# A change to a kernel

A Trainium2 kernel in raw Bass. Each change is traced through the code before it is run; then its result is given, and at the end why.

## The inputs

From the reference program:

~~~python
kernel_name = 'mk_conv_seq_d1_conv_nhwc768_a81cee'
_drawn_inputs = setup_inputs
def setup_inputs(seed: int = 0):
    np.random.seed(seed)
    _w = jnp.asarray
    def _rec_inputs():
        import jax
        import jax.numpy as jnp
        _gk = jax.random.key(seed)
        x = -4.65e-05 + 0.9999 * jax.random.normal(jax.random.fold_in(_gk, 1), (4, 128, 128, 768), jnp.float32)
        return x
    x = _rec_inputs()
    def _L0_conv_setup():
        import jax, jax.numpy as jnp
        import numpy as np
        B, H, W, C = (4, 128, 128, 768)
        NUM_BLOCKS = 8
        BLOCK = C // NUM_BLOCKS
        HSF = 1
        SCALE = 0.02
        LAMBD = 0.01
        HARD_FRAC = 1.0
        def softshrink(v, lambd):
            return jnp.where(v > lambd, v - lambd, jnp.where(v < -lambd, v + lambd, 0.0))
        key = jax.random.key(seed)
        ks = jax.random.split(key, 5)
        return {'x': jax.random.normal(ks[0], (B, H, W, C), dtype=jnp.float32), 'w1': SCALE * jax.random.normal(ks[1], (2, NUM_BLOCKS, BLOCK, BLOCK * HSF), dtype=jnp.float32), 'b1': SCALE * jax.random.normal(ks[2], (2, NUM_BLOCKS, BLOCK * HSF), dtype=jnp.float32), 'w2': SCALE * jax.random.normal(ks[3], (2, NUM_BLOCKS, BLOCK * HSF, BLOCK), dtype=jnp.float32), 'b2': SCALE * jax.random.normal(ks[4], (2, NUM_BLOCKS, BLOCK), dtype=jnp.float32)}
    _L0_conv_all = _L0_conv_setup()
    _L0_conv_in = {k: v for k, v in _L0_conv_all.items() if k in ('w1', 'b1', 'w2', 'b2', )}
    del _L0_conv_all
    return {
        "x": x,
        "L0_conv_w1": _L0_conv_in["w1"],
        "L0_conv_b1": _L0_conv_in["b1"],
        "L0_conv_w2": _L0_conv_in["w2"],
        "L0_conv_b2": _L0_conv_in["b2"],
    }
def setup_inputs(seed=0):
    import zlib
    import numpy as np
    out = dict(_drawn_inputs(seed))
    spreads = {}
    factors = {'L0_conv_b1': 8.0}
    for name, (base, spread) in spreads.items():
        noise = np.random.default_rng([zlib.crc32(name.encode()), seed]).standard_normal(out[name].shape)
        drawn = base * np.exp(spread * noise) if base else spread * noise
        out[name] = jnp.asarray(drawn.astype(out[name].dtype))
    for name, factor in factors.items():
        out[name] = (out[name] * factor).astype(out[name].dtype)
    return out
~~~

## The kernel

This version passes the check below. Parts that the changes do not touch are left out, as marked.

~~~python
from contextlib import ExitStack
import concourse.bass as bass
from concourse import mybir
ACT = mybir.ActivationFunctionType
ALU = mybir.AluOpType
F32 = mybir.dt.float32
F32R = mybir.dt.float32r
B, H, W, C = 4, 128, 128, 768
NB = 8
CB = C // NB
LAMBD = 0.01
HC = H // 2 + 1
HS = H // 2 - 1
HALF = 64
KW = W // 2 + 1
PAIRS = 2
STEPS = B * NB // PAIRS
BIG = 128
SMALL = 2 * CB - BIG
CUT = BIG - CB
CG = 4
LINE_SIZES = [CG] * 22 + [3, 2, 2, 1]
LINE_GROUPS = [(sum(LINE_SIZES[:i]), n) for i, n in enumerate(LINE_SIZES)]
NG = len(LINE_GROUPS)
assert sum(LINE_SIZES) == CB and NG % 2 == 0
RING = 5
def packer_a(g):
    return "act" if g < RING + 2 or g % 3 != 1 else "dve"
def mover(stage, g):
    if stage == 0:
        return "act" if g < 4 or g % 4 == 2 else "dve"
    return "dve" if g >= 21 and g % 2 else "act"
def upto(owner, g, who):
    return sum(owner(i) == who for i in range(g + 1))
PACKED_A = {who: upto(packer_a, NG - 1, who) for who in ("act", "dve")}
MOVED = {who: [upto(lambda g, s=s: mover(s, g), NG - 1, who) for s in (0, 1)] for who in ("act", "dve")}
GROUP_PAIRS = [[(k, 64 - k) for k in ks] for ks in
               [(1, 2, 3, 4), (0, 5, 6, 7)] + [range(k, k + 4) for k in range(8, 28, 4)] + [(28, 29), (30, 31)]]
GROUP_PAIRS.append([(32, None)])
NU = len(GROUP_PAIRS)
EDGES = 1
PARTS = [(u, h) for u in range(NU) for h in range(-(-len(GROUP_PAIRS[u]) // 2))]
NP = len(PARTS)
EARLY = RING * CG
FOLD_ROWS = 10
FOLDS = -(-HALF // FOLD_ROWS)
FOLD_IN = {1: (0, 1), 2: (2,), 3: (3,), 4: (4,), 5: (5,), 6: (6,)}
HG = 5
NF = HC // HG
AREA = 60 * H + 28 * CB
FIRST_LINES = 22
STORE_AFTER = (1, 3, 5, 7, 9, 11, 12)
LOAD_ROWS = 16
PIECES = HALF // LOAD_ROWS
STORE_OF_PIECE = (1, 3, 5, 6)
LOAD_AFTER = {2: 0, 4: 1, 6: 2}
COLS = {}
_at = 0
for _name, _n in (("fwd_w", W), ("fwd_w_odd", W), ("fwd_h", H), ("inv_h", H), ("inv_w_even", HALF), ("inv_w_odd", HALF),
                  ("merge_even", H), ("merge_odd", H)):
    COLS[_name] = (_at, _at + _n)
    _at += _n
TABLE = _at
FWD = 2 * W
MIX = {}
_at = 0
for _name, _n in (("w1_small_small", 2 * SMALL), ("w1_big", 2 * CB), ("w2_big", 2 * CB), ("w1_small_big", BIG),
                  ("w2_small", 2 * CB), ("b1", 2), ("b2", 2 * CB)):
    MIX[_name] = (_at, _at + _n)
    _at += _n
MIXED = _at
def transform_table():
    import numpy as np
    def cos(a, b):
        k = np.outer(a, b) % 128
        v = np.cos(2 * np.pi * k / 128)
        v[(k == 32) | (k == 96)] = 0.0
        return v
    def sin(a, b):
        return cos(a, b) * 0 + np.where(np.outer(a, b) % 64 == 0, 0.0, np.sin(2 * np.pi * (np.outer(a, b) % 128) / 128))
    n = np.concatenate([np.arange(0, 128, 2), np.arange(1, 128, 2)])
    kw = np.arange(1, 64)
    slot_kw = np.concatenate([np.arange(1, 32), [32], 64 - np.arange(1, 32)])
    kh = np.concatenate([np.arange(0, 65), -np.arange(1, 64)])
    fwd_w = np.zeros((128, 128))
    fwd_w[:, 0] = 1.0
    fwd_w[:, 1] = 1.0 - 2.0 * (n % 2)
    fwd_w[:, 2::2] = cos(n, slot_kw)
    fwd_w[:, 3::2] = -sin(n, slot_kw)
    fwd_w_odd = np.zeros((128, 128))
    fwd_w_odd[:, 0:2] = -fwd_w[:, 0:2]
    fwd_w_odd[:, 2::2] = fwd_w[:, 3::2]
    fwd_w_odd[:, 3::2] = -fwd_w[:, 2::2]
    half = np.arange(0, 65)
    fwd_h = np.zeros((128, 128))
    fwd_h[0:63] = cos(kw, kh)
    fwd_h[63] = 0.5 - (kh % 2)
    fwd_h[64:127] = sin(kw[::-1], kh)
    fwd_h[127] = 0.5
    inv_h = np.concatenate([cos(kh, half), sin(kh, kw)], 1)
    k = np.arange(1, 32)
    even, odd = n[:64], n[64:]
    inv_even, inv_odd = np.zeros((128, 64)), np.zeros((128, 64))
    for t, w in (("even", even), ("odd", odd)):
        c, d = 2.0 * cos(k, w), 2.0 * sin(k, w)
        c32, d32 = 2.0 * cos([32], w)[0], 2.0 * sin([32], w)[0]
        if t == "even":
            inv_even[0], inv_even[1:32], inv_even[32], inv_even[33:64] = 1.0, c, c32, -d
            inv_odd[64], inv_odd[65:96], inv_odd[96], inv_odd[97:128] = -1.0, -c, -c32, -d
        else:
            inv_even[64], inv_even[65:96], inv_even[96], inv_even[97:128] = 1.0, -d, -d32, c
            inv_odd[0], inv_odd[1:32], inv_odd[32], inv_odd[33:64] = -1.0, -d, -d32, -c
    flip = (kh[:, None] == -kh[None, :]) | ((kh[:, None] + kh[None, :]) == 128)
    eye = np.eye(128)
    merge_even = (eye + flip) / 2
    merge_odd = (eye - flip) / 2
    return np.concatenate([fwd_w / 128, fwd_w_odd / 128, fwd_h, inv_h, inv_even / 128, inv_odd / 128,
                           merge_even, merge_odd], 1).astype(np.float32)
def mixing_layout(w1, b1, w2, b2):
    import numpy as np
    w1, b1, w2, b2 = (np.asarray(a, dtype=np.float32) for a in (w1, b1, w2, b2))
    out = np.zeros((NB, 128, MIXED), np.float32)
    def part(name):
        a, b = MIX[name]
        return out[:, :, a:b]
    for name, w in (("w1_big", w1), ("w2_big", w2)):
        o = part(name)
        o[:, 0:CB, 0:CB], o[:, 0:CB, CB:] = w[0], w[1]
        o[:, CB:, 0:CB], o[:, CB:, CB:] = w[1][:, 0:CUT], w[0][:, 0:CUT]
    for lo in (0, SMALL):
        rows = slice(lo, lo + SMALL)
        o = part("w1_small_big")
        o[:, rows, 0:CB], o[:, rows, CB:] = w1[1][:, CUT:], w1[0][:, CUT:, 0:CUT]
        o = part("w2_small")
        o[:, rows, 0:CB], o[:, rows, CB:] = w2[1][:, CUT:], w2[0][:, CUT:]
        part("w1_small_small")[:, rows, rows] = w1[0][:, CUT:, CUT:]
        part("b1")[:, rows, 1] = b1[1][:, CUT:]
    part("b1")[:, 0:CB, 0], part("b1")[:, CB:, 0] = b1[0], b1[1][:, 0:CUT]
    part("b2")[:] = np.concatenate([b2[0], b2[1]], 1)[:, None, :]
    return out
def build(nc, x, mix, table, out):
    with ExitStack() as ctx:
        def sb(name, shape, dt=F32):
            return ctx.enter_context(nc.sbuf_tensor(name, shape, dt))
        def sem(name):
            return ctx.enter_context(nc.semaphore(name))
        def base():
            return -(-nc.sbuf_base // 32) * 32
        def over(name, shape, dt, at, words):
            return nc.alloc_sbuf_tensor_at(name, shape, dt, offset=at + 4 * words)
        area = base()
        sb("area", [128, AREA])
        zbig = [over(f"zbig{j}", [128, 8 * H], F32, area, 8 * H * j) for j in range(2)]
        zhi = over("zhi", [128, 8 * H], F32R, area, 16 * H)
        zlo = over("zlo", [128, 8 * H], F32R, area, 24 * H)
        zsmall_hi = [over(f"zsmall_hi{j}", [128, 4 * H], F32R, area, (32 + 4 * j) * H) for j in range(2)]
        zsmall_lo = [over(f"zsmall_lo{j}", [128, 4 * H], F32R, area, (40 + 4 * j) * H) for j in range(2)]
        hbig = over("hbig", [128, 8 * H], F32, area, 48 * H)
        hsmall = over("hsmall", [128, 4 * H], F32, area, 56 * H)
        biased = [over(f"biased{j}", [128, 8 * CB], F32, area, 60 * H + 8 * CB * j) for j in range(2)]
        clamped = over("clamped", [128, 8 * CB], F32, area, 60 * H + 16 * CB)
        edge = over("edge", [128, 2, 2 * CB], F32, area, 60 * H + 24 * CB)
        ucopy = [over(f"ucopy{g}", [128, HG, CB], F32, area, AREA - (NF - g) * HG * CB) for g in range(NF)]
        tab = sb("tab", [128, TABLE])
        xs = [sb(f"x{p}", [W, H, CB]) for p in range(PAIRS)]
        ydg = sb("ydg", [128, 128, CB])
        yedge = sb("yedge", [128, 4, CB])
        row0 = sb("row0", [128, CB])
        wts = sb("wts", [128, MIXED])
        w1hi = sb("w1hi", [128, 3 * BIG], F32R)
        w1lo = sb("w1lo", [128, 3 * BIG], F32R)
        rings = sb("rings", [128, RING * CG, 128])
        ring = [rings[:, j * CG:(j + 1) * CG, :] for j in range(RING)]
        ps = ctx.enter_context(nc.psum_tensor("ps", [128, 8, 512], F32))
        fwd_loaded = sem("fwd_loaded")
        table_loaded = sem("table_loaded")
        cleared = sem("cleared")
        x_loaded = [[sem(f"x_loaded{p}_{i}") for i in range(PIECES)] for p in range(PAIRS)]
        stored = [[sem(f"stored{p}_{i}") for i in range(PIECES)] for p in range(PAIRS)]
        weights_loaded = sem("weights_loaded")
        signs_set = sem("signs_set")
        row0_done = sem("row0_done")
        row0_copied = sem("row0_copied")
        row0_moved = sem("row0_moved")
        pair_sums = sem("pair_sums")
        pairs_folded = sem("pairs_folded")
        line_packed_act = sem("line_packed_act")
        line_packed_dve = sem("line_packed_dve")
        line_done = sem("line_done")
        line_act = sem("line_act")
        line_dve = sem("line_dve")
        edges_copied = sem("edges_copied")
        zbig_done = sem("zbig_done")
        zsmall_done = sem("zsmall_done")
        zbig_ready = sem("zbig_ready")
        zsmall_hi_ready = sem("zsmall_hi_ready")
        zsmall_ready = sem("zsmall_ready")
        small_mixed = sem("small_mixed")
        big_mixed = sem("big_mixed")
        w1hi_ready = sem("w1hi_ready")
        w1lo_ready = sem("w1lo_ready")
# ... lines 202 to 220 left out
        v_done = sem("v_done")
        uv_ready = sem("uv_ready")
        y_plus = sem("y_plus")
        batch_ready = [sem(f"batch_ready{i}") for i in range(len(STORE_AFTER))]
        line_pack_sems = {"act": line_packed_act, "dve": line_packed_dve}
        line_sems = {"act": line_act, "dve": line_dve}
        def mat(name):
            a, b = COLS[name]
            return tab[:, a:b]
        def w1_parts(t):
            return t[:, 0:BIG], t[:, BIG:2 * BIG], t[:, 2 * BIG:3 * BIG]
        def w1_sources():
            a, b = MIX["w1_small_small"][0], MIX["w1_small_big"][0]
            return (wts[:, a:a + 2 * BIG], slice(0, 2 * BIG)), (wts[:, b:b + BIG], slice(2 * BIG, 3 * BIG))
        def mix_part(name):
            a, b = MIX[name]
            return wts[:, a:b]
        Z_BANK, BIG_BANK, SMALL_BANK, OUT_BANK = 0, 1, 3, 4
        E_BANK = OUT_BANK + 1
        ROW0_BANK = 2
        FIRST_BANK = 5
        def line_bank(stage, g):
            return (g + FIRST_BANK) % 8 if stage == 0 else g % 8
        def row_bank(g):
            return 2 * ((g + 1) % 4)
        def lines_before(q, stage, g):
            return 2 * NG * q + stage * NG + g
        def moved_count(q, stage, g, who):
            return sum(MOVED[who]) * q + (MOVED[who][0] if stage else 0) + upto(lambda i: mover(stage, i), g, who)
        def wait_moved(engine, q, stage, g):
            who = mover(stage, g)
            engine.wait_ge(line_sems[who], moved_count(q, stage, g, who))
        def batch_of(g):
            return next(i for i, last in enumerate(STORE_AFTER) if g <= last)
        def batch_part(g):
            return 2 if g == NF - 1 else 1
        def wait_batch(engine, q, g):
            engine.wait_ge(batch_ready[batch_of(g)], 2 * q + 4)
        def line_moves(stage, g):
            c, n = LINE_GROUPS[g]
            rows = 127 if stage == 0 else 128
            return (ydg[0:rows, :, c:c + n],
                    ps[0:rows, line_bank(stage, g), 0:n * 128].rearrange("p (c k) -> p k c", c=n))
        def fold_rows(i):
            return max(FOLD_ROWS * i, 1), min(FOLD_ROWS * i + FOLD_ROWS, HALF)
        def line_pack_moves(p, g):
            c, n = LINE_GROUPS[g]
            return ring[g % RING][:, 0:n, 0:127], xs[p][:, 1:128, c:c + n].rearrange("p h c -> p c h")
        def mirror_sums(slots, to, a, b):
            x, y = (ydg[:, o + 2 * a:o + 2 * b, slots].rearrange("p (k r) c -> p k r c", r=2) for o in (0, HALF))
            to = to.rearrange("p c (t m) -> p m t c", t=2)
            return (to[:, a:b], x, y), (to[:, 32 + a:32 + b, ::-1, :], x, y)
        def plain_slots(slots, to):
            return (to.rearrange("p c (t i m) -> p c i t m", t=2, i=2)[:, :, :, :, 0],
                    ydg[:, :, slots].rearrange("p (i s) c -> p c i s", i=2)[:, :, :, 0:2])
        def group_slots(g):
            c, n = LINE_GROUPS[g]
            return slice(c, c + n), ring[g % RING][:, 0:n, :]
        def spectrum(kw):
            if kw in (0, KW - 1):
                return yedge, (0 if kw == 0 else 2)
            return ydg, 2 * kw if kw < 32 else HALF + 2 * (64 - kw) * (kw > 32)
        def evens(u):
            return [a for a, _ in GROUP_PAIRS[u]]
        def odds(u):
            return [b for _, b in GROUP_PAIRS[u] if b is not None]
        def part_pairs(u, h):
            return GROUP_PAIRS[u][2 * h:2 * h + 2]
        def halves(u):
            return 2 if odds(u) else 1
        def part_at(u, h):
            return PARTS.index((u, h)) + 1
        def last_part(u):
            return part_at(u, (len(GROUP_PAIRS[u]) - 1) // 2)
        def z_bank(u, what):
            if u < 2 and what != 0:
                return OUT_BANK + 2 * u + (what == "small")
            return Z_BANK
        def out_set(u, h):
            return 1 if u == NU - 2 else h
        def out_banks(u, h):
            bank = OUT_BANK + 2 * out_set(u, h)
            return slice(bank, bank + 2)
        def set_before(u, h):
            return max([part_at(*o) for o in PARTS[:part_at(u, h) - 1] if out_set(*o) == out_set(u, h)], default=0)
        def small_rows(u):
            return BIG if odds(u) else SMALL
        def odd_rows(g):
            return max(HG * g, 1), min(HG * g + HG, H // 2)
        def mirror(t, a, b):
            return t[:, H - a:H - b:-1, :]
        with nc.Block() as block:
            @block.sync
            def _(sp):
                sp.dma_start(tab[:, 0:FWD], table[:, 0:FWD]).then_inc(fwd_loaded, 16)
                def load_piece(n, b, p, i):
                    src = x[bass.ds(b, 1), :, :, bass.ds(n * CB, CB)].rearrange("o h (m t) c -> (o t) m h c", t=2)
                    a, e = i * LOAD_ROWS, (i + 1) * LOAD_ROWS
                    for lo, hi in ((a, e + (e == HALF)), (H + 1 - e, H + 1 - max(a, 1))):
                        for t in range(2):
                            sp.dma_start(xs[p][t * HALF:(t + 1) * HALF, lo:hi, :],
                                         src[t, :, lo:hi, :]).then_inc(x_loaded[p][i], 16)
                def load_x(n, b, p):
                    for i in range(PIECES):
                        load_piece(n, b, p, i)
                def piece_of_store(i):
                    return next(j for j, last in enumerate(STORE_OF_PIECE) if i <= last)
                def wait_stored(t, p, i):
                    n = sum(piece_of_store(k) == i for k in range(len(STORE_AFTER)))
                    sp.wait_ge(stored[p][i], (t + 1) * 64 * n)
                def load_next(q, t, p, i):
                    wait_stored(t, p, i)
                    load_piece((q + PAIRS) // B, (q + PAIRS) % B, p, i)
                def load_weights(n):
                    sp.dma_start(wts[:], mix[bass.ds(n, 1)].rearrange("o p c -> (o p) c")).then_inc(weights_loaded, 16)
                load_x(0, 0, 0)
                sp.dma_start(tab[:, FWD:TABLE], table[:, FWD:TABLE]).then_inc(table_loaded, 16)
# ... lines 338 to 369 left out
            def _(pe):
                def forward_lines(q, p):
                    pe.wait_ge(uv_ready, NF * q + NF - 3)
                    for g in range(NG):
                        bank = line_bank(0, g)
                        if g > 7:
                            wait_moved(pe, q, 0, g - 8)
                        elif g % 2 and g < 7:
                            pe.wait_ge(uv_ready, NF * q + NF - 3 + (g + 1) // 2)
                        who = packer_a(g)
                        pe.wait_ge(line_pack_sems[who], PACKED_A[who] * q + upto(packer_a, g, who))
# ... lines 381 to 386 left out
                def transform_row0(q, p):
                    pe.wait_ge(pairs_folded, FOLDS * (q + 1))
                    pe.matmul(ps[:, ROW0_BANK, 0:CB], mat("fwd_w"), xs[p][:, 0, :],
                              start=True, stop=True).then_inc(row0_done, 1)
# ... lines 391 to 406 left out
                def lines_moved(q, stage, g=NG - 1):
                    for who in ("act", "dve"):
                        pe.wait_ge(line_sems[who], moved_count(q, stage, g, who))
                def fwd_big(q, u, h):
# ... lines 411 to 418 left out
                    pairs = part_pairs(u, h)
                    for k, kw in enumerate([a for a, _ in pairs] + [b for _, b in pairs if b is not None]):
                        t, s = spectrum(kw)
                        mm = pe.matmul(ps[:, z_bank(u, h), k * H:(k + 1) * H],
                                       t[:, s:s + 2, :].rearrange("p k c -> p (k c)")[:, 0:BIG], mat("fwd_h"),
                                       start=True, stop=True)
                    mm.then_inc(zbig_done, 1)
                def fwd_small(q, u):
                    if u > 1:
                        pe.wait_ge(zbig_ready, NP * q + last_part(u))
                    for k, pair in enumerate(GROUP_PAIRS[u]):
                        for i, kw in enumerate(pair):
                            if kw is not None:
                                t, s = spectrum(kw)
                                mm = pe.matmul(ps[i * SMALL:(i + 1) * SMALL, z_bank(u, "small"), k * H:(k + 1) * H],
                                               t[:, s + 1, CUT:CB], mat("fwd_h"), start=True, stop=True)
                    mm.then_inc(zsmall_done, 1)
                def mix1_whole(q, u):
# ... lines 437 to 441 left out
                    for i in range(halves(u)):
                        cols = slice(i * n, (i + 1) * n)
                        o = ps[:, BIG_BANK + i, 0:n]
                        pe.matmul(o, w1_parts(w1lo)[1], zhi[:, cols], start=True, stop=False)
                        pe.matmul(o, w1_parts(w1hi)[1], zhi[:, cols], start=False, stop=False)
                    if u:
                        pe.wait_ge(hsmall_ready, NU * q + u)
                    pe.wait_ge(zlo_ready, NU * q + u + 1)
                    pe.wait_ge(zsmall_ready, NU * q + u + 1)
                    for i in range(halves(u)):
                        cols = slice(i * n, (i + 1) * n)
                        mm = pe.matmul(ps[:, BIG_BANK + i, 0:n], w1_parts(w1hi)[1], zlo[:, cols], start=False, stop=False)
                    mm.then_inc(split_read, 1)
                    r = small_rows(u)
                    o = ps[0:r, SMALL_BANK, 0:n]
                    hi, lo = (w1_parts(w)[0][0:r, 0:r] for w in (w1hi, w1lo))
                    zh, zl = (z[u % 2][0:r, 0:n] for z in (zsmall_hi, zsmall_lo))
                    pe.matmul(o, lo, zh, start=True, stop=False)
                    pe.matmul(o, hi, zh, start=False, stop=False)
                    pe.matmul(o, hi, zl, start=False, stop=False)
                def mix1_columns(q, u):
                    n = len(evens(u)) * H
                    for i in range(halves(u)):
                        mm = pe.matmul(ps[i * SMALL:(i + 1) * SMALL, SMALL_BANK, 0:n],
                                       mix_part("w1_big")[:, BIG:2 * CB], zbig[u % 2][:, i * n:(i + 1) * n],
                                       start=False, stop=True)
                    mm.then_inc(small_mixed, 1)
                def mix1_rows(q, u):
                    n = len(evens(u)) * H
                    hi, lo = w1_parts(w1hi)[2], w1_parts(w1lo)[2]
                    zh, zl = zsmall_hi[u % 2], zsmall_lo[u % 2]
                    for w, z, stop in ((lo, zh, False), (hi, zh, False), (hi, zl, True)):
                        for i in range(halves(u)):
                            half = slice(i * SMALL, (i + 1) * SMALL)
                            mm = pe.matmul(ps[:, BIG_BANK + i, 0:n], w[half], z[half, 0:n], start=False, stop=stop)
                    mm.then_inc(big_mixed, 1)
                def mix2_outputs(u, h):
                    for k in range(len(part_pairs(u, h))):
                        for i in range(halves(u)):
                            yield (ps[:, out_banks(u, h).start + i, k * 2 * CB:(k + 1) * 2 * CB], 2 * h + k, i, k == 0)
                def mix2_whole(q, u):
                    pe.wait_ge(hbig_ready, NU * q + u + 1)
                    n = len(evens(u))
                    for h in range(-(-n // 2)):
                        if set_before(u, h):
                            pe.wait_ge(bias_done, NP * q + set_before(u, h))
                        for o, pair, i, first in mix2_outputs(u, h):
                            k = i * n + pair
                            mm = pe.matmul(o, hbig[:, k * H:(k + 1) * H], mix_part("w2_big"),
                                           start=first, stop=False, skip_group_check=True)
                    mm.then_inc(hbig_read, 1)
                def mix2_rows(q, u):
                    pe.wait_ge(hsmall_ready, NU * q + u + 1)
                    for h in range(-(-len(evens(u)) // 2)):
                        for o, pair, i, _ in mix2_outputs(u, h):
                            half = slice(i * SMALL, (i + 1) * SMALL)
                            mm = pe.matmul(o, hsmall[half, pair * H:(pair + 1) * H], mix_part("w2_small")[half],
                                           start=False, stop=True, skip_group_check=True)
                        mm.then_inc(mix2_done, 1)
                def merge(q):
                    pe.wait_ge(shrunk, NP * q + part_at(EDGES, 0))
                    pe.wait_ge(bias_done, NP * q + part_at(NU - 3, 0))
                    o = ps[:, E_BANK, 0:2 * CB].rearrange("p (k c) -> p k c", k=2)
                    pe.matmul(o, mat("merge_even"), edge[:, :, 0:CB], start=True, stop=False)
                    pe.matmul(o, mat("merge_odd"), edge[:, :, CB:2 * CB], start=False, stop=True).then_inc(merge_done, 1)
                def keep_warm(q, n):
                    pe.wait_ge(zsmall_ready, NU * q + NU)
                    for i in range(n):
                        pe.matmul(ps[:, Z_BANK, 0:H], mat("inv_h"), mat("fwd_h"), start=True, stop=True)
                def quarters(g, cols):
                    a, b = odd_rows(g)
                    top, low = slice(0, HALF), slice(HALF, W)
                    v, u = (ps[:, row_bank(g) + i, 0:n * CB].rearrange("p (h c) -> p h c", c=CB)[:, :, cols]
                            for i, n in ((1, b - a), (0, HG)))
                    yv, yu = ydg[:, HC + a - 1:HC + b - 1, cols], ydg[:, HG * g:HG * g + HG, cols]
                    even, odd = mat("inv_w_even"), mat("inv_w_odd")
                    pe.matmul(v[low], odd[top], yv[top], start=True, stop=True)
                    mv = pe.matmul(v[top], odd[low], yv[low], start=True, stop=True)
                    pe.matmul(u[top], even[top], yu[top], start=True, stop=True)
                    mu = pe.matmul(u[low], even[low], yu[low], start=True, stop=True)
                    return mv, mu
                def rows(q, g):
                    if g >= 4:
                        pe.wait_ge(uv_ready, NF * q + NF + g - 3)
                        pe.sem_inc(row_banks_free, 1)
                    mv, mu = quarters(g, slice(0, CB))
                    mv.then_inc(v_done, 1)
                    mu.then_inc(u_done, 1)
                def first_rows(q):
                    c = LINE_GROUPS[FIRST_LINES][0]
                    lines_moved(q, 1, FIRST_LINES - 1)
                    pe.sem_inc(row_banks_free, 1)
                    quarters(0, slice(0, c))
                    lines_moved(q, 1)
                    pe.sem_inc(row_banks_free, 1)
                    mv, mu = quarters(0, slice(c, CB))
                    mv.then_inc(v_done, 1)
                    mu.then_inc(u_done, 1)
                def to_inverse(q, t, p):
                    forward_lines(q, p)
                    pe.wait_ge(table_loaded, 16)
                    lines_moved(q, 0)
                    pe.wait_ge(row0_moved, 32 * (q + 1))
                    for it in range(NU):
                        fwd_big(q, it, 0)
                        if it == 1 and p == 0:
                            pe.wait_ge(signs_set, t + 1)
                            pe.wait_ge(w1lo_ready, t + 1)
                        if it == 1:
                            fwd_big(q, it, 1)
                        if it >= 1:
# ... lines 553 to 571 left out
                def step(t, last):
                    for p in range(PAIRS):
                        q = t * PAIRS + p
                        keep_warm(q, 4)
                        transform_row0(q + 1, 1 - p)
                        inverse_lines(q)
                        first_rows(q)
                        for g in range(1, NF):
                            rows(q, g)
                        if not (last and p == PAIRS - 1):
                            to_inverse(q + 1, t + p, 1 - p)
                pe.wait_ge(fwd_loaded, 16)
# ... lines 584 to 590 left out
            def _(act):
                def pack_lines(q, p, g):
                    if g >= RING:
                        act.wait_ge(line_done, lines_before(q, 0, g - RING) + 1)
                    act.copy(*line_pack_moves(p, g)).then_inc(line_packed_act, 1)
                def pack(q, g):
                    act.wait_ge(line_done, lines_before(q, 1, g - RING) + 1)
                    act.copy(*plain_slots(*group_slots(g))).then_inc(packed_act, 1)
                def lines(q, p, stage):
                    for g in range(NG):
                        if mover(stage, g) == "act":
                            act.wait_ge(line_done, lines_before(q, stage, g) + 1)
                            act.copy(*line_moves(stage, g)).then_inc(line_act, 1)
                        n = g + RING
                        if n < NG and stage:
                            pack(q, n)
                        elif n < NG and packer_a(n) == "act":
                            pack_lines(q, p, n)
                def copy_row0(q):
                    act.wait_ge(row0_done, q + 1)
                    act.copy(row0[:], ps[:, ROW0_BANK, 0:CB]).then_inc(row0_copied, 1)
                def move_row0(q):
                    act.wait_ge(row0_copied, q + 1)
                    act.dma_start(ydg[127:128, :, :], row0[:]).then_inc(row0_moved, 16)
                    act.dma_start(yedge[127:128, 0:4:2, :],
                                  row0[0:2]).then_inc(row0_moved, 16)
                def copy_big(q, u, h):
                    if u == 0 and h == 0:
                        wait_batch(act, q - 1, NF - 1)
                    act.wait_ge(zbig_done, NP * q + part_at(u, h))
                    if u >= 2:
                        act.wait_ge(big_mixed, NU * q + u - 1)
                    k, n, m = len(part_pairs(u, h)) * H, len(evens(u)) * H, halves(u)
                    dst = zbig[u % 2][:, 0:m * n].rearrange("p (i n) -> p i n", i=m)[:, :, 2 * h * H:2 * h * H + k]
                    act.copy(dst, ps[:, z_bank(u, h), 0:m * k].rearrange("p (i n) -> p i n", i=m)).then_inc(zbig_ready, 1)
                def round_big(q, u):
                    act.wait_ge(zbig_ready, NP * q + last_part(u))
                    if u:
                        act.wait_ge(split_read, NU * q + u)
                    n = halves(u) * len(evens(u)) * H
                    act.copy(zhi[:, 0:n], zbig[u % 2][:, 0:n]).then_inc(zhi_ready, 1)
                def round_small(q, u):
                    act.wait_ge(zsmall_done, NU * q + u + 1)
                    if u >= 2:
                        act.wait_ge(big_mixed, NU * q + u - 1)
                    n, r = len(GROUP_PAIRS[u]) * H, small_rows(u)
                    act.copy(zsmall_hi[u % 2][0:r, 0:n],
                             ps[0:r, z_bank(u, "small"), 0:n]).then_inc(zsmall_hi_ready, 1)
                def relu(q, u):
                    n, r, m = len(evens(u)) * H, small_rows(u), halves(u)
# ... lines 641 to 644 left out
                    act.activation(hbig[:, 0:m * n].rearrange("p (i n) -> p i n", i=m),
                                   ps[:, BIG_BANK:BIG_BANK + m, 0:n], ACT.Relu, bias=b1[:, 0:1]).then_inc(hbig_ready, 1)
                    act.wait_ge(small_mixed, NU * q + u + 1)
                    if u:
# ... lines 649 to 651 left out
                def step(t, last):
                    for p in range(PAIRS):
# ... lines 654 to 680 left out
                        act.copy(ydg[:, 0:2, :].rearrange("p k c -> p (k c)"),
                                 ps[:, E_BANK, 0:2 * CB]).then_inc(merged, 1)
                        act.wait_ge(row0_moved, 32 * (q + 1))
                        copy_row0(q + 1)
# ... lines 685 to 687 left out
                        if not (last and p == PAIRS - 1):
                            act.wait_ge(pairs_folded, FOLDS * (q + 2))
                            act.wait_ge(line_done, lines_before(q + 1, 0, 0))
                            for g in range(RING):
                                pack_lines(q + 1, 1 - p, g)
                            act.wait_ge(v_done, NF * q + NF)
                            act.wait_ge(u_done, NF * q + NF)
                            move_row0(q + 1)
                act.wait_ge(cleared, 1)
# ... lines 697 to 705 left out
            def _(dve):
                def fold(q, p, i):
                    a, b = fold_rows(i)
                    xp, xm = xs[p][:, a:b, :], mirror(xs[p], a, b)
                    if i == FOLDS - 1:
                        edges = xs[p][:, 0:HALF + 1:HALF, :]
                        dve.tensor_tensor(edges, edges, edges, ALU.add)
                    dve.tensor_tensor(xp, xp, xm, ALU.add).then_inc(pair_sums, 1)
                    dve.wait_ge(pair_sums, FOLDS * q + i + 1)
                    dve.scalar_tensor_tensor(xm, xm, -2.0, xp, ALU.mult, ALU.add).then_inc(pairs_folded, 1)
                def pack_lines(q, p, g):
                    dve.wait_ge(line_done, lines_before(q, 0, g - RING) + 1)
                    dve.tensor_copy(*line_pack_moves(p, g)).then_inc(line_packed_dve, 1)
                def pack(q, g):
                    dve.wait_ge(line_done, lines_before(q, 1, g - RING) + 1)
                    sums, differences = mirror_sums(*group_slots(g), 1, 32)
                    dve.tensor_tensor(*sums, ALU.add)
                    dve.tensor_tensor(*differences, ALU.subtract).then_inc(packed_dve, 1)
                def lines(q, p, stage):
                    for g in range(NG):
# ... lines 726 to 728 left out
                        if stage == 0:
                            n = g + RING
                            if n < NG and packer_a(n) == "dve":
                                pack_lines(q, p, n)
                        else:
                            n = g + RING
                            if n < NG:
                                pack(q, n)
                def copy_edges(q):
                    for who in ("act", "dve"):
                        dve.wait_ge(line_sems[who], moved_count(q, 0, NG - 1, who))
                    dve.tensor_copy(yedge[0:HALF, 0:4:2, :], ydg[0:HALF, 0:2, :])
                    dve.tensor_copy(yedge[HALF:127, 1:4:2, :], ydg[HALF:127, 0:2, :]).then_inc(edges_copied, 1)
                def split_weights(t):
                    dve.wait_ge(w1hi_ready, t + 1)
                    for w, to in w1_sources():
                        mm = dve.tensor_tensor(w1lo[:, to], w, w1hi[:, to], ALU.subtract)
                    mm.then_inc(w1lo_ready, 1)
                def remainder(q, u):
                    dve.wait_ge(zhi_ready, NU * q + u + 1)
                    n = halves(u) * len(evens(u)) * H
                    dve.tensor_tensor(zlo[:, 0:n], zbig[u % 2][:, 0:n], zhi[:, 0:n], ALU.subtract).then_inc(zlo_ready, 1)
                    n, r = len(GROUP_PAIRS[u]) * H, small_rows(u)
                    dve.wait_ge(zsmall_hi_ready, NU * q + u + 1)
                    dve.tensor_tensor(zsmall_lo[u % 2][0:r, 0:n], ps[0:r, z_bank(u, "small"), 0:n],
                                      zsmall_hi[u % 2][0:r, 0:n], ALU.subtract).then_inc(zsmall_ready, 1)
                def shrink(q, u, h):
                    pairs, m = part_pairs(u, h), halves(u)
                    ne, at = len(pairs), part_at(u, h)
                    n = m * ne * 2 * CB
                    v, c = biased[at % 2][:, 0:n], clamped[:, 0:n]
                    def parts(t):
                        return t.rearrange("p (i k c) -> p i k c", i=m, c=2 * CB)
                    d = ps[:, out_banks(u, h), 0:ne * 2 * CB][:, 0:m].rearrange("p i (k c) -> p i k c", c=2 * CB)
                    b2 = mix_part("b2").rearrange("p (i k c) -> p i k c", i=1, k=1).broadcast_to([128, m, ne, 2 * CB])
                    dve.wait_ge(mix2_done, NP * q + at)
                    if at > 1:
                        dve.wait_ge(shrunk, NP * q + at - 1)
                    else:
                        wait_batch(dve, q - 1, NF - 1)
                    dve.tensor_tensor(parts(v), d, b2, ALU.add).then_inc(bias_done, 1)
                    dve.wait_ge(bias_done, NP * q + at)
                    dve.tensor_scalar(c, v, LAMBD, -LAMBD, ALU.min, ALU.max).then_inc(clamp_done, 1)
                    dve.wait_ge(clamp_done, NP * q + at)
                    first = 0
                    if (u, h) == (EDGES, 0):
                        e = parts(c)[:, :, 0, :]
                        dve.tensor_tensor(e, parts(v)[:, :, 0, :], e, ALU.subtract).then_inc(edge_ready, 1)
                        dve.wait_ge(edge_ready, q + 1)
                        halves_of = edge[:].rearrange("p k (r c) -> p k r c", r=2)
                        for r in range(2):
                            pair = e[:, :, r * CB:(r + 1) * CB]
                            dve.tensor_tensor(halves_of[:, r, r, :], pair[:, 0], pair[:, 1], ALU.add)
                            dve.tensor_tensor(halves_of[:, 1 - r, r, :], pair[:, 0], pair[:, 1], ALU.subtract)
                        first = 1
                    k = pairs[first][0]
                    if m == 1:
                        dst = ydg[:, HALF:HALF + 2, :].rearrange("p s c -> p (s c)")
                        dve.tensor_tensor(dst, v, c, ALU.subtract).then_inc(shrunk, 1)
                        dve.wait_ge(shrunk, NP * q + at)
                        dve.tensor_copy(rings[:].rearrange("p c (t m) -> p t c m", t=2)[:, :, 0:EARLY, 32],
                                        ydg[:, HALF:HALF + 2, 0:EARLY]).then_inc(early_packed, 1)
                        return
                    dst = ydg[:].rearrange("p (i s) c -> p i s c", i=2)[:, :, 2 * k:2 * (k + ne - first), :]
                    dst = dst.rearrange("p i (k r) c -> p i k (r c)", r=2)
                    dve.tensor_tensor(dst, parts(v)[:, :, first:ne, :], parts(c)[:, :, first:ne, :],
                                      ALU.subtract).then_inc(shrunk, 1)
                    dve.wait_ge(shrunk, NP * q + at)
                    if at == 1:
                        dve.wait_ge(line_done, lines_before(q, 1, 0))
                    sums, differences = mirror_sums(slice(0, EARLY), rings[:], k, k + ne - first)
                    dve.tensor_tensor(*sums, ALU.add)
                    dve.tensor_tensor(*differences, ALU.subtract).then_inc(early_packed, 1)
                def add_halves(q, p, g):
                    a, b = odd_rows(g)
                    xm = mirror(xs[p], a, b)
                    u, v = (ps[:, row_bank(g) + i, 0:HG * CB].rearrange("p (h c) -> p h c", c=CB) for i in (0, 1))
                    dve.wait_ge(v_done, NF * q + g + 1)
                    dve.scalar_tensor_tensor(xm, xm, 0.5, v[:, 0:b - a, :], ALU.mult, ALU.add)
                    dve.wait_ge(u_done, NF * q + g + 1)
                    lo = a - HG * g
                    for h in (0, HALF):
                        if HG * g <= h < HG * g + HG:
                            dve.scalar_tensor_tensor(xs[p][:, h, :], xs[p][:, h, :], 0.5, u[:, h - HG * g, :],
                                                     ALU.mult, ALU.add)
                    dve.scalar_tensor_tensor(ucopy[g][:, 0:b - a, :], xs[p][:, a:b, :], 0.5, u[:, lo:lo + b - a, :],
                                             ALU.mult, ALU.add).then_inc(uv_ready, 1)
                def wait_loaded(p, times, i):
                    a, b = fold_rows(i)
                    for piece in range(a // LOAD_ROWS, (b - 1) // LOAD_ROWS + 1):
                        dve.wait_ge(x_loaded[p][piece], times * 64)
                def fold_in(q, t, p, it):
                    for i in FOLD_IN[it]:
                        wait_loaded(1 - p, t + 1 + p, i)
                        fold(q + 1, 1 - p, i)
                def to_mixing(q, t, p):
                    lines(q, p, 0)
                    copy_edges(q)
                    if p == 0:
                        split_weights(t)
                    remainder(q, 0)
                    remainder(q, 1)
                def step(t, last):
                    for p in range(PAIRS):
                        q = t * PAIRS + p
                        fold_next = not (last and p == PAIRS - 1)
                        if fold_next:
                            fold_in(q, t, p, 1)
                        else:
                            dve.memset(clamped[0:1, 0:1], 0.0).then_inc(pairs_folded, FOLDS)
                        for it in range(2, NU + 2):
                            if it < NU:
                                remainder(q, it)
                            for h in range(2):
                                if (it - 2, h) in PARTS:
                                    shrink(q, it - 2, h)
                            if it in FOLD_IN and fold_next:
                                fold_in(q, t, p, it)
                        dve.wait_ge(shrunk, NP * q + NP)
                        lines(q, p, 1)
                        for g in range(NF):
                            add_halves(q, p, g)
                        if fold_next:
                            to_mixing(q + 1, t + p, 1 - p)
                dve.memset(yedge[:], 0.0).then_inc(cleared, 1)
                dve.memset(clamped[0:1, 0:1], 0.0).then_inc(uv_ready, NF)
                dve.memset(clamped[0:1, 1:2], 0.0).then_inc(y_plus, NF)
                for i, ready in enumerate(batch_ready):
                    dve.memset(clamped[0:1, 2 + i:3 + i], 0.0).then_inc(ready, 2)
                dve.wait_ge(uv_ready, NF)
                dve.wait_ge(y_plus, NF)
                for ready in batch_ready:
                    dve.wait_ge(ready, 2)
# ... lines 862 to 870 left out
            def _(pool):
                def step(t):
                    for p in range(PAIRS):
                        q = t * PAIRS + p
                        for g in range(NF):
                            a, b = odd_rows(g)
                            u, xm = ucopy[g][:, 0:b - a, :], mirror(xs[p], a, b)
                            pool.wait_ge(uv_ready, NF * q + NF + g + 1)
                            pool.tensor_tensor(xs[p][:, a:b, :], u, xm, ALU.add).then_inc(y_plus, 1)
                            pool.wait_ge(y_plus, NF * q + NF + g + 1)
                            pool.tensor_tensor(xm, u, xm, ALU.subtract).then_inc(batch_ready[batch_of(g)], batch_part(g))
                with pool.Fori(0, STEPS) as t:
                    step(t)
def kernel(x, L0_conv_w1, L0_conv_b1, L0_conv_w2, L0_conv_b2):
    import numpy as np
    import concourse.bacc as bacc
    from concourse.bass_utils import run_bass_kernel_spmd
    nc = bacc.Bacc("TRN2", target_bir_lowering=False, num_devices=1)
    arrays = {"x": x, "mix": mixing_layout(L0_conv_w1, L0_conv_b1, L0_conv_w2, L0_conv_b2),
              "table": transform_table()}
    arrays = {name: np.ascontiguousarray(a) for name, a in arrays.items()}
    args = [nc.dram_tensor(f"in_{name}", a.shape, mybir.dt.from_np(a.dtype), kind="ExternalInput").ap()
            for name, a in arrays.items()]
    out = nc.dram_tensor("out", (B, H, W, C), F32, kind="ExternalOutput").ap()
# ... lines 895 to 898 left out
~~~

## The check

Each version is built for the chip and then run in the instruction-level simulator with its race detector on. The run must end, and the outputs must be finite and agree with the reference within bounds. A version can fail by a data race, a semaphore race, a deadlock, NaN or inf, wrong values, a read of memory that it has not written, or a refusal by the build. The simulator fills memory that was never written with NaN and refuses most reads of bytes that still belong to an earlier tile.

## Change 1, to the kernel above

~~~diff
--- before.py
+++ after.py
@@ -97,7 +97,7 @@
     fwd_h[63] = 0.5 - (kh % 2)
     fwd_h[64:127] = sin(kw[::-1], kh)
     fwd_h[127] = 0.5
-    inv_h = np.concatenate([cos(kh, half), sin(kh, kw)], 1)
+    inv_h = np.concatenate([cos(kh, half), sin(kh, kw[::-1])], 1)
     k = np.arange(1, 32)
     even, odd = n[:64], n[64:]
     inv_even, inv_odd = np.zeros((128, 64)), np.zeros((128, 64))
@@ -149,7 +149,12 @@
         def over(name, shape, dt, at, words):
             return nc.alloc_sbuf_tensor_at(name, shape, dt, offset=at + 4 * words)
         area = base()
-        sb("area", [128, AREA])
+        WORDS = AREA + PAIRS * H * CB
+        x_at = [AREA + p * H * CB for p in range(PAIRS)]
+        ucopy_at = [AREA - (NF - g) * HG * CB for g in range(NF)]
+        whole = sb("whole", [128, WORDS])
+        xs = [whole[:, at:at + H * CB].rearrange("p (h c) -> p h c", c=CB) for at in x_at]
+        ucopy = [whole[:, at:at + HG * CB].rearrange("p (h c) -> p h c", c=CB) for at in ucopy_at]
         zbig = [over(f"zbig{j}", [128, 8 * H], F32, area, 8 * H * j) for j in range(2)]
         zhi = over("zhi", [128, 8 * H], F32R, area, 16 * H)
         zlo = over("zlo", [128, 8 * H], F32R, area, 24 * H)
@@ -160,9 +165,7 @@
         biased = [over(f"biased{j}", [128, 8 * CB], F32, area, 60 * H + 8 * CB * j) for j in range(2)]
         clamped = over("clamped", [128, 8 * CB], F32, area, 60 * H + 16 * CB)
         edge = over("edge", [128, 2, 2 * CB], F32, area, 60 * H + 24 * CB)
-        ucopy = [over(f"ucopy{g}", [128, HG, CB], F32, area, AREA - (NF - g) * HG * CB) for g in range(NF)]
         tab = sb("tab", [128, TABLE])
-        xs = [sb(f"x{p}", [W, H, CB]) for p in range(PAIRS)]
         ydg = sb("ydg", [128, 128, CB])
         yedge = sb("yedge", [128, 4, CB])
         row0 = sb("row0", [128, CB])
@@ -511,9 +514,10 @@
                 def quarters(g, cols):
                     a, b = odd_rows(g)
                     top, low = slice(0, HALF), slice(HALF, W)
-                    v, u = (ps[:, row_bank(g) + i, 0:n * CB].rearrange("p (h c) -> p h c", c=CB)[:, :, cols]
-                            for i, n in ((1, b - a), (0, HG)))
-                    yv, yu = ydg[:, HC + a - 1:HC + b - 1, cols], ydg[:, HG * g:HG * g + HG, cols]
+                    v, u = (ps[:, row_bank(g) + i, lo * CB:HG * CB].rearrange("p (h c) -> p h c", c=CB)[:, :, cols]
+                            for i, lo in ((1, HG - (b - a) if g == 0 else 0), (0, 0)))
+                    v = v[:, 0:b - a]
+                    yv, yu = ydg[:, HC + HALF - b:HC + HALF - a, cols], ydg[:, HG * g:HG * g + HG, cols]
                     even, odd = mat("inv_w_even"), mat("inv_w_odd")
                     pe.matmul(v[low], odd[top], yv[top], start=True, stop=True)
                     mv = pe.matmul(v[top], odd[low], yv[low], start=True, stop=True)
@@ -801,18 +805,20 @@
                     dve.tensor_tensor(*differences, ALU.subtract).then_inc(early_packed, 1)
                 def add_halves(q, p, g):
                     a, b = odd_rows(g)
-                    xm = mirror(xs[p], a, b)
-                    u, v = (ps[:, row_bank(g) + i, 0:HG * CB].rearrange("p (h c) -> p h c", c=CB) for i in (0, 1))
+                    lo, n = a - HG * g, (b - a) * CB
+                    u = ps[:, row_bank(g), 0:HG * CB].rearrange("p (h c) -> p h c", c=CB)
                     dve.wait_ge(v_done, NF * q + g + 1)
-                    dve.scalar_tensor_tensor(xm, xm, 0.5, v[:, 0:b - a, :], ALU.mult, ALU.add)
                     dve.wait_ge(u_done, NF * q + g + 1)
-                    lo = a - HG * g
                     for h in (0, HALF):
                         if HG * g <= h < HG * g + HG:
                             dve.scalar_tensor_tensor(xs[p][:, h, :], xs[p][:, h, :], 0.5, u[:, h - HG * g, :],
                                                      ALU.mult, ALU.add)
-                    dve.scalar_tensor_tensor(ucopy[g][:, 0:b - a, :], xs[p][:, a:b, :], 0.5, u[:, lo:lo + b - a, :],
-                                             ALU.mult, ALU.add).then_inc(uv_ready, 1)
+                    both = xs[p][:, a:H - b + 2:H - b + 1 - a, :]
+                    both = bass.AP(both.tensor, both.offset, [both.ap[0], both.ap[1], [1, n]])
+                    sums = ps[:, row_bank(g):row_bank(g) + 2, lo * CB:lo * CB + n]
+                    halves_to = bass.AP(whole, ucopy_at[g],
+                                        [[WORDS, 128], [x_at[p] + (H - b + 1) * CB - ucopy_at[g], 2], [1, n]])
+                    dve.scalar_tensor_tensor(halves_to, both, 0.5, sums, ALU.mult, ALU.add).then_inc(uv_ready, 1)
                 def wait_loaded(p, times, i):
                     a, b = fold_rows(i)
                     for piece in range(a // LOAD_ROWS, (b - 1) // LOAD_ROWS + 1):
~~~

### Trace

1. The diff, hunk by hunk.
- Hunk 1: the sine half of `inv_h` takes `kw[::-1]`; this reorders 63 columns of the table.
- Hunk 2: `area` becomes `whole`, of `AREA + PAIRS*H*CB` words; `xs` and `ucopy` become views of `whole`.
- Hunk 3: the old `ucopy` tensors made by `over` and the old `xs` tensors go.
- Hunk 4: `quarters` changes the column offset of `v` in bank `row_bank(g)+1` and the `ydg` rows of `yv`.
- Hunk 5: `add_halves` merges the `xm` update and the `ucopy` write into one `scalar_tensor_tensor` with hand-built access patterns; `uv_ready`, `v_done` and `u_done` keep their counts.

2. Constants. CB = 96, HC = 65, HALF = 64, HG = 5, NF = 13. AREA = 7680 + 2688 = 10368 words. H*CB = 12288, so WORDS = 10368 + 24576 = 34944, `x_at` = [10368, 22656]. `ucopy_at[g]` = 10368 − (13−g)·480: 4128 for g=0, 7008 for g=6, 9888 for g=12. These equal the old offsets. The allocated words are 10368 + 2·12288 before and after; only `tab` moves, so space does not grow.

3. Table against `yv`. Columns 0..64 of `inv_h` are cosines for h = 0..64. Column 65+j was the sine for h = j+1 and is now the sine for h = 63−j. The body of `inverse_lines` is left out; `line_moves(1, g)` copies 128 values per channel into `ydg` rows 0..127, and the old `yv` index `HC + a - 1` ties row 65+j to column 65+j. New: `ydg[:, HC + HALF - b:HC + HALF - a]`.
- g=0: (a,b) = (1,5), rows 124..127, j = 59..62, h = 4,3,2,1.
- g=1: (5,10), rows 119..123, h = 9..5.
- g=12: (60,64), rows 65..68, h = 63..60.
So `v` row i now holds h = b−1−i. The other printed use of `inv_h` is `keep_warm`, which writes `Z_BANK` with `start=True`; `inverse_lines`, called after it in the same `step`, writes that bank anew with `start=True` before `line_moves` reads it, so the reordering does not reach the output there.

4. Does the reversed `v` meet the right row of x? `mirror(t, a, b)` is rows H−a down to H−b+1, so h pairs with row 128−h. The second block of `both` starts at row H−b+1 and ascends: row H−b+1+i = 128 − (b−1−i). That is the mirror of h = b−1−i, matching step 3. For g=1: rows 119..123 take v for h = 9..5, and 128−9 = 119.

5. The slice `xs[p][:, a:H - b + 2:H - b + 1 - a, :]`.
- g=0: 1:125:123 gives rows 1, 124.
- g=1: 5:120:114 gives rows 5, 119.
- g=6: (30,35), 30:95:64 gives rows 30, 94.
- g=12: 60:66:5 gives rows 60, 65.
Two rows each. The rebuilt pattern is [34944,128], [step·96, 2], [1,n], with n = 384, 480, 480, 384. For g=0 the second block covers rows 124..127 and ends at the end of `xs[p]`; for p=1 that is 22656 + 12288 = 34944, exactly the row end. For g=12 the blocks are rows 60..63 and 65..68, and row 64 stays untouched.

6. Is the destination `halves_to` right and encodable? The offset is `ucopy_at[g]`, partition step WORDS, one full row of `whole`, as the Trainium skill, SBUF — State Buffer, requires of dim 0. The second step is `x_at[p] + (H-b+1)*CB - ucopy_at[g]`. The same page warns that a step of 32768 elements fails code generation. The largest case is p=1, g=0: 22656 + 124·96 − 4128 = 22656 + 11904 − 4128 = 30432, below 32768. For p=1, g=12: 22656 + 6240 − 9888 = 19008. For p=0, g=0: 18144. All are smaller than one row, and 4128 + 30432 + 384 = 34944 stays within it. Block 0 lands on `ucopy[g]` rows 0..b−a−1, the bytes GpSimd reads as `ucopy[g][:, 0:b - a, :]`. Block 1 lands on rows H−b+1.., element for element where `both` reads them, an in-place update like the old `xm` line.

7. PSUM columns. `sums` is `ps[:, row_bank(g):row_bank(g)+2, lo*CB:lo*CB+n]`, one PSUM input; `row_bank` gives 2, 4, 6, 0, so the banks are at most 6 and 7.
- g=0: lo = 1, columns 96..479. Bank u holds h = 0..4 from column 0, so h = 1..4 are read. For v, `HG - (b - a)` = 1, so the view is columns 96..479, four rows, and `v[:, 0:4]` writes all of them. `first_rows` writes channels 0..87, then 88..95 (c = 88), both before `v_done` and `u_done` rise.
- g=1: lo = 0, columns 0..479 in both banks, all written.
- g=12: lo = 60 − 60 = 0, n = 384. v is written at rows 0..3, columns 0..383; u rows 0..3 are h = 60..63, and row 4 (h=64) goes to the edge instruction.
No unwritten column is read. In `quarters`, `v` has b−a rows like `yv`.

8. Waits removed and neighbours. The removed instruction carried no increment; both waits stay, now ahead of every read of the two banks. On VectorE the preceding edge instruction writes row 0 (g=0) or row 64 (g=12); the merged one touches rows 1..4 and 124..127, or 60..63 and 65..68, which are disjoint. `uv_ready` rides on the instruction that writes both `xm` and `ucopy`, so `pool.wait_ge(uv_ready, NF * q + NF + g + 1)` covers both reads, more directly than before. `pe.wait_ge(uv_ready, NF * q + NF + g - 3)` frees both banks after the read of group g−4.

9. Can the wide pattern race with GpSimd? While VectorE runs g+1, GpSimd works on `ucopy[g]` and rows a..b−1 and their mirrors. For g=1 that is words 4608..5087 and rows 5..9, 119..123; VectorE at g=2 touches words 5088..5567 and rows 10..14, 114..118. The other buffer `xs[1-p]` lies between or after the blocks and is not addressed. The byte sets are disjoint.

10. Writers under the new name. `ucopy` bytes are written through `whole` by `halves_to` and read through `whole` by GpSimd after `uv_ready`. `xs` is written through `whole` by `load_piece`, and `wait_loaded` precedes `fold`. The tensors from `over` share bytes 4128..10367 with `ucopy` at unchanged addresses; `wait_batch(act, q - 1, NF - 1)` in `copy_big` and `wait_batch(dve, ...)` in `shrink` order their rewrite after GpSimd's reads. After the last `shrink`, `dve.wait_ge(shrunk, NP * q + NP)` precedes `add_halves`. The store code and parts of `step` are left out.

11. Weighing. The table reversal, the `yv` rows, the PSUM offsets and the mirror rows agree for g = 0, 1 and 12; semaphore counts are unchanged; space is unchanged. The riskiest new access is `halves_to`: its second step peaks at 30432, under the 16-bit bound, and its end meets the row end exactly. The line that orders its readers is `.then_inc(uv_ready, 1)` on that same instruction, met by the GpSimd wait. A residual risk is a build refusal of a hand-built pattern, then a race report on the shared tensor; no printed line leads to either. The forecast is a pass.

Verdict before the run: it passes the check (chance of passing: 80 in 100).

### Result

The version passed the check. It also gave the right result on a Trainium2 chip.

## Why change 1 passed

A near version read memory that it had not written, or went out of bounds:

~~~text
RuntimeError: Attempt to read data for sbuf tensor ucopy0_63 (id: 21) accessed memory that's potentially conflicting with
  - whole_76 (line 150, 
~~~

From that version to this one:

~~~diff
--- before.py
+++ after.py
@@ -150,5 +150,10 @@
             return nc.alloc_sbuf_tensor_at(name, shape, dt, offset=at + 4 * words)
         area = base()
-        sb("area", [128, AREA])
+        WORDS = AREA + PAIRS * H * CB
+        x_at = [AREA + p * H * CB for p in range(PAIRS)]
+        ucopy_at = [AREA - (NF - g) * HG * CB for g in range(NF)]
+        whole = sb("whole", [128, WORDS])
+        xs = [whole[:, at:at + H * CB].rearrange("p (h c) -> p h c", c=CB) for at in x_at]
+        ucopy = [whole[:, at:at + HG * CB].rearrange("p (h c) -> p h c", c=CB) for at in ucopy_at]
         zbig = [over(f"zbig{j}", [128, 8 * H], F32, area, 8 * H * j) for j in range(2)]
         zhi = over("zhi", [128, 8 * H], F32R, area, 16 * H)
@@ -161,13 +166,5 @@
         clamped = over("clamped", [128, 8 * CB], F32, area, 60 * H + 16 * CB)
         edge = over("edge", [128, 2, 2 * CB], F32, area, 60 * H + 24 * CB)
-        ucopy_at = [AREA - (NF - g) * HG * CB for g in range(NF)]
-        ucopy = [over(f"ucopy{g}", [128, HG, CB], F32, area, at) for g, at in enumerate(ucopy_at)]
         tab = sb("tab", [128, TABLE])
-        x_at, xs = [], []
-        for p in range(PAIRS):
-            x_at.append((base() - area) // 4)
-            xs.append(sb(f"x{p}", [W, H, CB]))
-        WORDS = x_at[-1] + H * CB
-        whole = over("whole", [128, WORDS], F32, area, 0)
         ydg = sb("ydg", [128, 128, CB])
         yedge = sb("yedge", [128, 4, CB])
~~~

The easiest place to break is the merged `scalar_tensor_tensor` in `add_halves`. Its destination `halves_to = bass.AP(whole, ucopy_at[g], ...)` writes the `ucopy` bytes and the mirror rows of x in one instruction, so both blocks are written under the tensor `whole`. GpSimd then reads them as `ucopy[g][:, 0:b - a, :]` and `mirror(xs[p], a, b)`. The change keeps those reads under the same tensor: `ucopy = [whole[:, at:at + HG * CB]...]` and `xs = [whole[:, at:at + H * CB]...]` are views of `whole`.

The near version kept `ucopy` as separate tensors, `over(f"ucopy{g}", ...)`, and laid `whole = over("whole", [128, WORDS], F32, area, 0)` over them. The write went through `whole`, the read through `ucopy0`. The message names that pair: a read of `ucopy0_63` conflicting with `whole_76`. The printed part does not name the instruction; likely it is GpSimd's first `tensor_tensor` at g=0. The rule is inferred from the message and from the repair: the simulator refuses most reads through one tensor of bytes last written through another that overlaps it, GpSimd's `tensor_tensor` reads here among them. The addresses there appear to be the intended ones; that version on a chip is not run.

In the original kernel `ucopy0` also overlapped `area` and `zsmall_hi0`, but VectorE wrote it under its own name before each read. The largest second step, 30432, stays below the 32768 that the Trainium skill, SBUF — State Buffer, says fails code generation.

The trace in hindsight. Step 10 decided it: the `ucopy` bytes are written through `whole` by `halves_to` and read through `whole` by GpSimd, which is what the near version lacked. Step 2 is false where it says that only `tab` moves: `tab` stood between `area` and the x buffers, so both x buffers move too, down by the 896 words of `tab`. Step 10 calls 4128..10367 bytes; they are word offsets. Neither slip touches the verdict, and the other numbers hold when recounted. Step 3 rested on the left-out `inverse_lines` for the tie of table column 65+j to `ydg` row 65+j; step 10 rested on the left-out store code and parts of `step`. The pass settles both, along with the two doubts of step 11, a build refusal of the hand-built pattern and a race report on the shared tensor. The chip run confirms the values there too.

To carry over. When one instruction is made to write two buffers through a hand-built access pattern on a covering SBUF tensor, check that every later reader of those bytes, for as long as they were last written through that tensor, reads them through that same tensor, and that the step between the blocks stays below 32768 elements and inside the row.
